# A change to a kernel

A Trainium2 kernel in raw Bass. Each change is traced through the code before it is run; then its result is given, and at the end why.

## The inputs

The reference program's inputs, by name, type and shape:

~~~text
x: float32 [50000, 96]
src: int32 [25000]
dst: int32 [25000]
edge_attr_4: float32 [25000, 4]
L0_gnn_W: float32 [2, 96, 384]
L0_gnn_att_src: float32 [2, 4, 96]
L0_gnn_att_dst: float32 [2, 4, 96]
L0_gnn_bias: float32 [2, 96]
L0_gnn_gamma: float32 [2, 96]
L0_gnn_beta: float32 [2, 96]
L1_gnn_W: float32 [96, 96]
L1_gnn_att_src: float32 [4, 24]
L1_gnn_att_dst: float32 [4, 24]
L1_gnn_bias: float32 [96]
L1_gnn_gamma: float32 [96]
L1_gnn_beta: float32 [96]
L2_gnn_W1: float32 [96, 96]
L2_gnn_b1: float32 [96]
L2_gnn_W2: float32 [96, 96]
L2_gnn_b2: float32 [96]
L3_gnn_W_node: float32 [96, 96]
L3_gnn_b_node: float32 [96]
L3_gnn_g_node: float32 [96]
L3_gnn_beta_node: float32 [96]
L3_gnn_W_edge: float32 [4, 96]
L3_gnn_b_edge: float32 [96]
L3_gnn_g_edge: float32 [96]
L3_gnn_beta_edge: float32 [96]
L3_gnn_W_msg: float32 [288, 96]
L3_gnn_b_msg: float32 [96]
L3_gnn_g_msg: float32 [96]
L3_gnn_beta_msg: float32 [96]
~~~

## The kernel

This version passes the check below. Parts that the changes do not touch are left out, as marked.

~~~python
from contextlib import ExitStack
import concourse.bass as bass
from concourse import mybir
F32 = mybir.dt.float32
I32 = mybir.dt.int32
ALU = mybir.AluOpType
ACT = mybir.ActivationFunctionType
AX = mybir.AxisListType
N = 50000
E = 25000
D = 96
H = 4
DH = D // H
P = 125
NT = N // P
ET = E // P
K = 8
HALF = K // 2
NSTEP = NT // K
ESTEP = ET // K
ROW = D + 2 * H
AGG = D + 1
SPARE = 2 * K * P
CLEAR = (N + SPARE) // P // 16
# ... lines 25 to 31 stand in the diff
    class Signal:
        def __init__(self, name):
            self.sem = whole.enter_context(nc.semaphore(name))
            self.base = 0
        def at(self, count):
            return self.base + count
    def signal(name):
        if name not in signals:
            signals[name] = Signal(name)
        return signals[name]
    class Chain:
        def __init__(self, eng, sig, per, step=0):
            self.eng, self.sig, self.per, self.step, self.k = eng, sig, per, step, 0
        def link(self, ins):
            self.k += 1
            ins.then_inc(self.sig.sem, 1)
            self.eng.wait_ge(self.sig.sem, self.sig.at(self.per * self.step + self.k))
        def done(self):
            assert self.k == self.per, (self.k, self.per)
    def steps(eng, n, body):
        peel = 4 - n % 2
        for s in range(peel):
            body(s, s % 2, s // 2, s if s < 2 else None)
        with eng.Fori(0, (n - peel) // 2) as i:
            body(2 * i + peel, peel % 2, i + peel // 2, None)
            body(2 * i + peel + 1, (peel + 1) % 2, i + (peel + 1) // 2, None)
    class Step:
        def __init__(self, i, c, U):
            self.i, self.c, self.U = i, c, U
# ... lines 61 to 66 stand in the diff
            return self.c >= n
    def pipeline(eng, n, stages, U=2):
        deep = max(lag for lag, _ in stages)
        peel = 4 + deep
        while (n - peel) % U:
            peel += 1
        for c in range(peel):
            for lag, emit in stages:
                if c >= lag:
                    emit(Step(None, c - lag, U))
        with eng.Fori(0, (n - peel) // U) as i:
            for u in range(U):
                for lag, emit in stages:
                    emit(Step(i, peel + u - lag, U))
        for c in range(n, n + deep):
            for lag, emit in stages:
                if c - lag < n:
                    emit(Step(None, c - lag, U))
    def dram(name, shape):
        return nc.dram_tensor(name, shape, F32, kind="Internal").ap()
    t_h0 = dram("t_h0", [N, ROW])
    t_x1 = dram("t_x1", [N, ROW])
    t_g = dram("t_g", [N, ROW])
# ... lines 90 to 97 left out
    d_nf = dram("d_nf", [N, AGG])
    t_agg = dram("t_agg", [N + SPARE, AGG])
    def rows(table, step, w=None):
# ... lines 101 to 106 left out
    def sbw(name, shape, dt=F32):
        return whole.enter_context(nc.sbuf_tensor(name, shape, dt))
    ident = sbw("ident", [128, 128])
# ... lines 110 to 115 left out
    same_f = sbw("same_f", [P, ET])
# ... lines 117 to 128 left out
    def prepare():
        with ExitStack() as ctx:
            def sb(name, shape, dt=F32):
                return ctx.enter_context(nc.sbuf_tensor(name, shape, dt))
# ... lines 133 to 135 left out
            last = sb("last", [P, ET])
# ... lines 137 to 143 left out
            turned = ctx.enter_context(nc.psum_tensor("turned", [P, 2, P], F32))
# ... lines 145 to 148 left out
            def _(sp):
                sp.dma_start(src_idx[:, :], A["src"].rearrange("(p t) -> p t", t=ET)).then_inc(s_ld.sem, 16)
                sp.dma_start(dst_idx[:, :], A["dst"].rearrange("(p t) -> p t", t=ET)).then_inc(s_ld.sem, 16)
                sp.wait_ge(s_pool.sem, s_pool.at(1))
                sp.dma_start(next_i[0:P - 1, :],
                             A["dst"].rearrange("(p t) -> p t", t=ET)[1:P, 0:1], allow_slow_non_contiguous=True).then_inc(s_nx.sem, 16)
# ... lines 155 to 206 left out
            def _(pe):
                pe.wait_ge(s_dve.sem, s_dve.at(14))
                pe.wait_ge(s_pool.sem, s_pool.at(3))
                pe.transpose(turned[:, 0, :], rep[:, 0, :], ident[0:P, 0:P])
                pe.transpose(turned[:, 1, :], rep[:, 1, :], ident[0:P, 0:P]).then_inc(s_pe.sem, 1)
# ... lines 212 to 216 left out
    def norm_stats(dve, link, x, bn, tmp, s_var):
        for k in range(K):
            ins = dve.bn_stats(bn[:, k, :], x[:, k, :])
# ... lines 220 to 229 left out
    def bn_coefficients(name, gram, n, gamma, beta, scale, shift, bias=None):
        with ExitStack() as ctx:
# ... lines 232 to 240 left out
            def _(sp):
                for k, v in [(0, gamma), (1, beta)] + ([(10, bias)] if bias is not None else []):
                    sp.dma_start(col[:, k:k + 1], v.rearrange("(d a) -> d a", a=1),
                                 allow_slow_non_contiguous=True).then_inc(s_ld.sem, 16)
            @block.vector
            def _(dve):
# ... lines 247 to 252 left out
                dve.tensor_tensor(col[:, 5:6], col[:, 3:4], col[:, 4:5], ALU.subtract).then_inc(s_var.sem, 1)
# ... lines 254 to 269 left out
            def _(act):
                act.wait_ge(s_var.sem, s_var.at(1))
                nc.scalar.activation(col[:, 5:6], col[:, 5:6], ACT.Sqrt, bias=eps_col[0:D, :]).then_inc(s_dev.sem, 1)
            @block.tensor
            def _(pe):
                pe.wait_ge(s_dve.sem, s_dve.at(n_link - 2))
                pe.transpose(wide[:, 0, :], rep[:, 0, :], ident[0:D, 0:D])
                pe.transpose(wide[:, 1, :], rep[:, 1, :], ident[0:D, 0:D]).then_inc(s_pe.sem, 1)
# ... lines 278 to 282 left out
    def gat_weights(name, wide, W, a_src, a_dst, heads, at_a, at_mean):
        width = W.shape[1]
        dh = width // heads
        with ExitStack() as ctx:
# ... lines 287 to 293 left out
            def _(sp):
                sp.dma_start(w[:, :, :], W.rearrange("c (h d) -> c h d", h=heads)).then_inc(s_ld.sem, 16)
                sp.dma_start(a[:, 0, :, :], a_src.partition_broadcast(D)).then_inc(s_ld.sem, 16)
                sp.dma_start(a[:, 1, :, :], a_dst.partition_broadcast(D)).then_inc(s_ld.sem, 16)
# ... lines 298 to 313 left out
    def node_phase(name, kind, loads, stores, width, weights, gat=None, held=None, bias=None, gamma=None,
# ... lines 315 to 318 left out
        U = 8 if kind == "layer" else 4
        deep = 2 if held is not None else 4
        normed = kind != "gat" and kind != "gcn"
# ... lines 322 to 324 left out
        with ExitStack() as ctx:
            def sb(nm, shape, dt=F32):
                return ctx.enter_context(nc.sbuf_tensor(f"{name}_{nm}", shape, dt))
            ins = [sb(f"in{j}", [P, deep, K, w]) for j, (_, w) in enumerate(loads)]
# ... lines 329 to 353 left out
            pT = ctx.enter_context(nc.psum_tensor(f"{name}_pT", [D, R_pT, 2, 512], F32))
# ... lines 355 to 357 left out
            s_w, s_set, s_front, s_pool = signal("weights"), signal("setup"), signal("front"), signal("pool_ready")
            s_var, s_dev, s_scale = signal("var_ready"), signal("dev_ready"), signal("scale_ready")
            s_var0, s_dev0, s_scale0 = signal("var0_ready"), signal("dev0_ready"), signal("scale0_ready")
            s_norm, s_h, s_tr, s_hT = signal("normed"), signal("h_ready"), signal("turned"), signal("hT_ready")
            s_mm, s_ev, s_ev2 = signal("product_ready"), signal("product_used"), signal("product_used2")
# ... lines 363 to 385 left out
                def _(dve):
                    dve.memset(hT[:, :, :, :], 1.0)
                    if kind == "last":
                        dve.memset(outs[2][:, :, :, :], 1.0)
                        dve.memset(zeros[:, :], 0.0)
                    if kind == "first":
                        dve.memset(blank[:, :, :], 0.0)
                    dve.memset(wide[:, :], 0.0).then_inc(s_set.sem, 1)
# ... lines 394 to 459 left out
            def _(dve):
# ... lines 461 to 464 left out
                def front(t):
# ... lines 466 to 506 left out
                def scale(t):
# ... lines 508 to 548 left out
            def _(act):
# ... lines 550 to 553 left out
                def apply(t, j, x, y, func, ready, done):
                    act.wait_ge(ready.sem, ready.at(t.s + 1))
                    for k in range(K):
                        last = nc.scalar.activation(y[:, k, 0:D], x[:, k, 0:D], func,
                                                    scale=tmp[:, t.c % R_tmp, j, 5, k:k + 1], bias=tmp[:, t.c % R_tmp, j, 6, k:k + 1])
# ... lines 559 to 601 left out
            def _(pe):
                def turn(t):
                    pe.wait_ge(s_h.sem, s_h.at(t.s + 1))
                    if t.after(R_pT):
                        pe.wait_ge(s_hT.sem, s_hT.at(t.s + 1 - R_pT))
                    for k in range(K):
                        last = pe.transpose(pT[:, t.c % R_pT, k // HALF, (k % HALF) * P:(k % HALF + 1) * P],
                                            buf_h(t)[:, k, 0:D], ident[0:P, 0:P])
                    last.then_inc(s_tr.sem, 1)
                def product(t):
# ... lines 612 to 707 left out
    def aggregate_phase(name, held, with_count, gram):
        with ExitStack() as ctx:
# ... lines 710 to 717 left out
            def _(sp):
                def load(t):
# ... lines 720 to 724 left out
                    sp.dma_start(held[:, bass.ds(t.s * K, K), :], rows(d_y, t.s)).then_inc(s_y[t.c % 4].sem, 16)
# ... lines 726 to 728 left out
            def _(dve):
                dve.memset(zeros[:, :], 0.0).then_inc(s_z.sem, 1)
                def add(t):
                    dve.wait_ge(s_y[t.c % 4].sem, s_y[t.c % 4].at(16 * (t.turn(4) + 1)))
                    dve.wait_ge(s_c[t.c % 4].sem, s_c[t.c % 4].at(16 * (t.turn(4) + 1)))
                    if with_count:
                        dve.tensor_copy(count[:, bass.ds(t.s * K, K)], c[:, t.c % 4, :, D]).then_inc(s_dve.sem, 1)
# ... lines 736 to 745 left out
            def _(act):
                def keep(t):
                    act.wait_ge(s_h.sem, s_h.at(t.s + 1))
                    nc.scalar.copy(held[:, bass.ds(t.s * K, K), :], c[:, t.c % 4, :, 0:D]).then_inc(s_cp.sem, 1)
                pipeline(act, NSTEP, [(0, keep)], 4)
                if with_count:
                    act.wait_ge(s_one.sem, s_one.at(1))
                    nc.scalar.activation(dinv[:, :], dinv[:, :], ACT.Sqrt).then_inc(s_root.sem, 1)
            @block.tensor
            def _(pe):
                pe.wait_ge(s_z.sem, s_z.at(1))
                gram_edge(pe, gram, zeros, True)
                def add_up(t):
                    pe.wait_ge(s_h.sem, s_h.at(t.s + 1))
                    gram_step(pe, gram, c[:, t.c % 4]).then_inc(s_st.sem, 1)
                pipeline(pe, NSTEP, [(0, add_up)], 4)
                gram_edge(pe, gram, zeros, False)
# ... lines 763 to 773 left out
    def gather_step(pool, chain, s, parts):
        for idx, ring_idx, _, _, _, _ in parts:
            ins = pool.tensor_copy(ring_idx, idx[:, bass.ds(s * K, K)])
            chain.k += 1
            ins.then_inc(chain.sig.sem, 1)
        pool.wait_ge(chain.sig.sem, chain.sig.at(chain.per * s + chain.k))
        pool.nop(nofuse=True)
        for _, ring_idx, table, ring, w, sig in parts:
# ... lines 782 to 784 left out
    def scatter_step(pool, chain, ring_idx, sums, sig, step):
        chain.link(pool.tensor_copy(ring_idx, out_idx[:, bass.ds(step * K, K)]))
        pool.nop(nofuse=True)
        for k in range(K):
            pool.indirect_dma_start(out=t_agg, out_offset=GATHER(ap=ring_idx[:, k:k + 1], axis=0),
                                    in_=sums[:, k, :], in_offset=None).then_inc(sig.sem, 16)
    def run_sums(dve, chain, s, b, ks, sums, same, msg, s_m):
        for k in ks:
            prev = sums[:, b, k - 1, :] if k else sums[:, 1 - b, K - 1, :]
            ins = dve.scalar_tensor_tensor(sums[:, b, k, :], prev, same[:, b, k:k + 1], msg[:, k, :],
# ... lines 795 to 797 left out
            else:
                ins.then_inc(s_m.sem, 1)
                dve.wait_ge(s_m.sem, s_m.at(s + 1))
# ... lines 801 to 808 left out
            def _(pe):
                pe.matmul(pc[:, :], mask_f[:, :], tail, start=True, stop=True).then_inc(s_pe.sem, 1)
            @block.vector
            def _(dve):
                dve.wait_ge(s_pe.sem, s_pe.at(1))
                dve.tensor_copy(carry[:, :], pc[:, :]).then_inc(s_dve.sem, 1)
                dve.wait_ge(s_g.sem, s_g.at(16))
                dve.wait_ge(s_dve.sem, s_dve.at(1))
                dve.tensor_tensor(row[:, 1, :], row[:, 0, :], carry[:, :], ALU.add).then_inc(s_dve.sem, 1)
            @block.gpsimd
            def _(pool):
                pool.indirect_dma_start(out=row[:, 0, :], out_offset=None, in_=t_agg,
                                        in_offset=GATHER(ap=fix_idx[:, :], axis=0)).then_inc(s_g.sem, 16)
                pool.wait_ge(s_dve.sem, s_dve.at(2))
                pool.nop(nofuse=True)
                pool.indirect_dma_start(out=t_agg, out_offset=GATHER(ap=fix_idx[:, :], axis=0), in_=row[:, 1, :],
                                        in_offset=None).then_inc(s_s.sem, 16)
                pool.wait_ge(s_s.sem, s_s.at(16))
# ... lines 827 to 830 left out
    def softmax(name, e, e_self, alpha, factor):
        with ExitStack() as ctx:
            def sb(nm, shape):
                return ctx.enter_context(nc.sbuf_tensor(f"{name}_{nm}", shape, F32))
# ... lines 835 to 837 left out
            turned = ctx.enter_context(nc.psum_tensor(f"{name}_turned", [P, 2, 512], F32))
            summed = ctx.enter_context(nc.psum_tensor(f"{name}_summed", [P, 2, H], F32))
# ... lines 840 to 843 left out
            def _(dve):
# ... lines 845 to 868 left out
                c.link(dve.tensor_tensor(e_self, e_self, fw[:, :, :], ALU.subtract))
                dve.wait_ge(s_exp.sem, s_exp.at(1))
                c.link(scans(e, same_f, same_b, ALU.mult, ALU.add, 0.0))
                dve.tensor_copy(ends[:, 0, :], fw[:, :, ET - 1])
# ... lines 873 to 875 left out
                c.link(scans(e, same_f, same_b, ALU.mult, ALU.add, carry))
                c.link(dve.tensor_tensor(den[:, :, :], fw[:, :, :], bw[:, :, :], ALU.add))
                c.link(dve.tensor_tensor(den[:, :, :], den[:, :, :], e, ALU.subtract))
                c.link(dve.scalar_tensor_tensor(den[:, :, :], den[:, :, :], 1e-16, e_self, ALU.add, ALU.add))
                c.link(dve.reciprocal(den[:, :, :], den[:, :, :]))
                c.link(dve.scalar_tensor_tensor(alpha, e, factor, den[:, :, :], ALU.mult, ALU.mult))
                c.done()
            @block.scalar
            def _(act):
                act.wait_ge(s_dve.sem, s_dve.at(9))
                nc.scalar.activation(e, e, ACT.Exp)
                nc.scalar.activation(e_self, e_self, ACT.Exp).then_inc(s_exp.sem, 1)
            @block.tensor
            def _(pe):
                pe.wait_ge(s_dve.sem, s_dve.at(3))
                for j in range(2):
                    for h in range(H):
                        last = pe.transpose(turned[:, j, h * P:(h + 1) * P], rep[:, j, h, :], ident[0:P, 0:P])
                last.then_inc(s_pe.sem, 1)
                pe.wait_ge(s_dve.sem, s_dve.at(11))
                pe.matmul(summed[:, 0, :], mask_f[:, :], ends[:, 0, :], start=True, stop=True)
                pe.matmul(summed[:, 1, :], mask_b[:, :], ends[:, 1, :], start=True, stop=True).then_inc(s_pe.sem, 1)
        s_dve.base += n_link
        s_pe.base += 2
        s_exp.base += 1
    def gat_edges(name, table, W):
# ... lines 902 to 908 stand in the diff
                xd = ctx.enter_context(nc.sbuf_tensor(f"{name}_xd", [P, 2, K, ROW], F32))
# ... lines 910 to 915 stand in the diff
                    def body(s, b, q, first):
                        if first is None:
                            pool.wait_ge(s_used.sem, s_used.at(s - 1))
                        gather_step(pool, Chain(pool, s_pool, 2, s), s,
                                    [(src_idx, idx[:, b, 0, :], table, xs[:, b], ROW, s_g[0][b]),
                                     (dst_idx, idx[:, b, 1, :], table, xd[:, b], ROW, s_g[1][b])])
                    steps(pool, ESTEP, body)
                @block.vector
                def _(dve):
                    def body(s, b, q, first):
# ... lines 926 to 938 stand in the diff
            s_pool.base += 2 * ESTEP
            s_used.base += ESTEP
            softmax(name, e[:, :, :], e_self[:, :, :], alpha[:, :, :], 1.0 / H if W is not None else 1.0)
            sums = sbo("sums", [P, 2, K, AGG])
            with ExitStack() as ctx:
                def sb(nm, shape, dt=F32):
# ... lines 945 to 963 stand in the diff
                @block.gpsimd
                def _(pool):
                    def body(s, b, q, first):
                        pool.wait_ge(s_m.sem, s_m.at(s + 1))
                        scatter_step(pool, Chain(pool, s_pool, 1, s), idx[:, b, :], sums[:, b], s_sc[b], s)
                    steps(pool, ESTEP, body)
                    pool.wait_ge(s_sc[0].sem, s_sc[0].at(16 * K * ((ESTEP + 1) // 2)))
# ... lines 971 to 977 stand in the diff
                        c = Chain(dve, s_dve, links, s)
                        at = bass.ds(s * K, K)
                        c.link(dve.tensor_copy(al[:, b, :, :], alpha[:, :, at].rearrange("p h k -> p k h")))
# ... lines 981 to 1045 stand in the diff
            s_dve.base += links * ESTEP
            s_m.base += ESTEP
            s_set.base += 1
# ... lines 1049 to 1058 stand in the diff
            def sb(nm, shape, dt=F32):
                return ctx.enter_context(nc.sbuf_tensor(f"{name}_{nm}", shape, dt))
            sums = sb("sums", [P, 2, K, AGG])
            x = sb("x", [P, 2, K, AGG])
            same = sb("same", [P, 2, K])
            idx = sb("idx", [P, 2, 2, K], I32)
            s_g = [signal(f"gather_a{b}") for b in range(2)]
            s_sc = [signal(f"scatter_{b}") for b in range(2)]
            s_pool, s_dve, s_m, s_set = signal("pool_chain"), signal("dve_chain"), signal("sums_ready"), signal("setup")
            links = 1 + (K - 1)
            with nc.Block() as block:
                @block.gpsimd
                def _(pool):
                    pool.wait_ge(s_set.sem, s_set.at(1))
                    pool.nop(nofuse=True)
                    def body(s, b, q, first):
                        c = Chain(pool, s_pool, 2, s)
                        c.k = 0 if first == 0 else -1
                        gather_step(pool, c, s, [(src_idx, idx[:, b, 0, :], table, x[:, b], D, s_g[b])])
                        if first != 0:
                            pool.wait_ge(s_m.sem, s_m.at(s))
                            scatter_step(pool, c, idx[:, 1 - b, 1, :], sums[:, 1 - b], s_sc[1 - b], s - 1)
                    steps(pool, ESTEP, body)
                    pool.wait_ge(s_m.sem, s_m.at(ESTEP))
                    b = (ESTEP - 1) % 2
                    c = Chain(pool, s_pool, 2, ESTEP)
                    c.k = -1
                    scatter_step(pool, c, idx[:, b, 1, :], sums[:, b], s_sc[b], ESTEP - 1)
                    pool.wait_ge(s_sc[0].sem, s_sc[0].at(16 * K * ((ESTEP + 1) // 2)))
                    pool.wait_ge(s_sc[1].sem, s_sc[1].at(16 * K * (ESTEP // 2)))
                @block.vector
                def _(dve):
# ... lines 1091 to 1093 left out
                    dve.memset(x[:, :, :, :], 1.0).then_inc(s_set.sem, 1)
                    dve.wait_ge(s_set.sem, s_set.at(1))
                    def body(s, b, q, first):
                        c = Chain(dve, s_dve, links, s)
                        c.link(dve.tensor_copy(same[:, b, :], same_f[:, bass.ds(s * K, K)]))
                        dve.wait_ge(s_g[b].sem, s_g[b].at(16 * K * (q + 1)))
                        if first is None:
                            dve.wait_ge(s_sc[b].sem, s_sc[b].at(16 * K * q))
                        run_sums(dve, c, s, b, range(K), sums, same, x[:, b], s_m)
                        c.done()
# ... lines 1104 to 1108 left out
                    def _(sp):
                        mlp.load(sp)
                    @block.scalar
                    def _(act):
                        mlp.features(act)
                    @block.tensor
                    def _(pe):
                        mlp.products(pe)
# ... lines 1117 to 1125 left out
    class EdgeMlp:
        def __init__(self, ctx, name, wmsg):
            def sb(nm, shape, dt=F32):
                return ctx.enter_context(nc.sbuf_tensor(f"{name}_{nm}", shape, dt))
# ... lines 1130 to 1140 left out
            pT = ctx.enter_context(nc.psum_tensor(f"{name}_pT", [4, 2, 512], F32))
            pY = ctx.enter_context(nc.psum_tensor(f"{name}_pY", [D, 2, 512], F32))
            pC = ctx.enter_context(nc.psum_tensor(f"{name}_pC", [AGG, D], F32))
            s_ld, s_now, s_tr, s_hT = signal("mlp_load"), signal("h_ready"), signal("turned"), signal("hT_ready")
            s_mm, s_ev, s_dve, s_dev = signal("product_ready"), signal("product_used"), signal("mlp_chain"), signal("mlp_dev")
            s_pe, s_set, s_acc = signal("mlp_done"), signal("mlp_setup"), signal("squared")
            def load(sp):
                column = lambda v: v.rearrange("(d a) -> d a", a=1)
                sp.dma_start(attr[:, :, :], A["edge_attr_4"].rearrange("(p t) c -> p t c", t=ET)).then_inc(s_ld.sem, 16)
# ... lines 1150 to 1154 left out
                sp.dma_start(bm[D:AGG, :], row1(A["L3_gnn_b_msg"])).then_inc(s_ld.sem, 16)
            def prepare_shift(dve):
                dve.memset(shift[:, :], 0.0).then_inc(s_set.sem, 1)
            def coefficients(dve):
                dve.wait_ge(s_set.sem, s_set.at(1))
# ... lines 1160 to 1175 left out
            def features(act):
                act.wait_ge(s_ld.sem, s_ld.at(16 * 7))
                def step(t):
                    nc.scalar.copy(now[:, t.b], attr[:, bass.ds(t.s * K, K), :]).then_inc(s_now.sem, 1)
                    for h in range(2):
                        act.wait_ge(s_tr.sem, s_tr.at(2 * t.s + h + 1))
                        if t.after(2):
                            act.wait_ge(s_mm.sem, s_mm.at(2 * (t.s - 1)))
                        nc.scalar.copy(aT[:, t.b, h, :], pT[:, h, 0:HALF * P]).then_inc(s_hT.sem, 1)
                    for h in range(2):
                        act.wait_ge(s_mm.sem, s_mm.at(2 * t.s + h + 1))
                        if t.after(1) or h:
                            act.wait_ge(s_acc.sem, s_acc.at(2 * t.s + h))
                        nc.scalar.activation(r[:, h, :], pY[:, h, 0:HALF * P], ACT.Relu, bias=cols[:, 0:1],
                                             accum_out=acc[:, 0, bass.ds(2 * t.s + h, 1)]).then_inc(s_ev.sem, 1)
                        act.wait_ge(s_ev.sem, s_ev.at(2 * t.s + h + 1))
                        nc.scalar.activation(r2[:, :], r[:, h, :], ACT.Square,
                                             accum_out=acc[:, 1, bass.ds(2 * t.s + h, 1)]).then_inc(s_acc.sem, 1)
# ... lines 1194 to 1197 left out
            def products(pe):
                pe.wait_ge(s_ld.sem, s_ld.at(16 * 7))
                def step(t):
                    pe.wait_ge(s_now.sem, s_now.at(t.s + 1))
                    for h in range(2):
                        if t.after(1):
                            pe.wait_ge(s_hT.sem, s_hT.at(2 * t.s))
# ... lines 1205 to 1207 left out
                        last.then_inc(s_tr.sem, 1)
                    for h in range(2):
                        pe.wait_ge(s_hT.sem, s_hT.at(2 * t.s + h + 1))
                        if t.after(1):
                            pe.wait_ge(s_ev.sem, s_ev.at(2 * t.s))
                        pe.matmul(pY[:, h, 0:HALF * P], we[:, :], aT[:, t.b, h, :], start=True,
                                  stop=True).then_inc(s_mm.sem, 1)
# ... lines 1215 to 1228 left out
    def message_edges(name, wmsg, gram):
        with ExitStack() as ctx:
            def sb(nm, shape, dt=F32):
                return ctx.enter_context(nc.sbuf_tensor(f"{name}_{nm}", shape, dt))
# ... lines 1233 to 1241 left out
            msg = sb("msg", [P, 2, K, AGG])
            zeros = sb("zeros", [P, AGG])
            sums = sb("sums", [P, 2, K, AGG])
            same = sb("same", [P, 2, K])
# ... lines 1246 to 1251 left out
            s_sc = [signal(f"scatter_{b}") for b in range(2)]
            s_pool, s_dve, s_m, s_set = signal("pool_chain"), signal("dve_chain"), signal("sums_ready"), signal("setup")
            s_ld, s_now, s_ta, s_aT = signal("load_a0"), signal("h_ready"), signal("turned"), signal("hT_ready")
            s_ea, s_f, s_tx, s_xT = signal("edge_product"), signal("features"), signal("rows_turned"), signal("rows_ready")
            s_mm, s_relu, s_st = signal("product_ready"), signal("normed"), signal("summed")
            links = 1 + (K - 1)
            with nc.Block() as block:
                @block.sync
                def _(sp):
                    sp.dma_start(attr[:, :, :], A["edge_attr_4"].rearrange("(p t) c -> p t c", t=ET))\
                        .then_inc(s_ld.sem, 16)
                    sp.dma_start(we[:, :], A["L3_gnn_W_edge"]).then_inc(s_ld.sem, 16)
                    sp.dma_start(be[:, :], A["L3_gnn_b_edge"].rearrange("(d a) -> d a", a=1),
                                 allow_slow_non_contiguous=True).then_inc(s_ld.sem, 16)
                    for j in range(2):
                        sp.dma_start(w[:, j, :], A["L3_gnn_W_msg"][j * D:(j + 1) * D, :]).then_inc(s_ld.sem, 16)
                @block.gpsimd
                def _(pool):
# ... lines 1270 to 1276 left out
                    def scatter(t):
                        pool.wait_ge(s_m.sem, s_m.at(t.s + 1))
# ... lines 1279 to 1282 left out
                    pool.wait_ge(s_sc[0].sem, s_sc[0].at(16 * K * ((ESTEP + 1) // 2)))
                    pool.wait_ge(s_sc[1].sem, s_sc[1].at(16 * K * (ESTEP // 2)))
                @block.vector
                def _(dve):
# ... lines 1287 to 1289 left out
                    dve.memset(msg[:, :, :, :], 1.0).then_inc(s_set.sem, 1)
                    dve.wait_ge(s_set.sem, s_set.at(1))
                    def rows_back(t):
                        for j in range(2):
                            dve.wait_ge(s_tx.sem, s_tx.at(2 * t.s + j + 1))
                            if t.after(1):
                                dve.wait_ge(s_mm.sem, s_mm.at(t.s))
                            dve.tensor_copy(xT[:, j], pX[:, j, :, 0:HALF * P]).then_inc(s_xT.sem, 1)
                    def run(t):
# ... lines 1299 to 1301 left out
                        if t.after(2):
                            dve.wait_ge(s_sc[t.b].sem, s_sc[t.b].at(16 * K * t.q))
# ... lines 1304 to 1307 left out
                def _(act):
                    act.wait_ge(s_ld.sem, s_ld.at(80))
                    act.wait_ge(s_set.sem, s_set.at(1))
                    def features(t):
                        nc.scalar.copy(now[:, t.b], attr[:, bass.ds(t.s * K, K), :]).then_inc(s_now.sem, 1)
                        for j in range(2):
                            act.wait_ge(s_ta.sem, s_ta.at(2 * t.s + j + 1))
                            nc.scalar.copy(aT[:, j, :], pA[0:4, 0:HALF * P]).then_inc(s_aT.sem, 1)
                            act.wait_ge(s_ea.sem, s_ea.at(2 * t.s + j + 1))
                            if t.after(1):
                                act.wait_ge(s_mm.sem, s_mm.at(t.s))
# ... lines 1319 to 1330 left out
                def _(pe):
# ... lines 1332 to 1346 left out
                    def turn(t):
# ... lines 1348 to 1355 left out
                    def product(t):
# ... lines 1357 to 1385 left out
    def last_sum(name):
        with ExitStack() as ctx:
            def sb(nm, shape, dt=F32):
                return ctx.enter_context(nc.sbuf_tensor(f"{name}_{nm}", shape, dt))
# ... lines 1390 to 1393 left out
            s_dve, s_ev, s_pool = signal("dve_chain"), signal("product_used"), signal("pool_ready")
# ... lines 1395 to 1448 left out
            def _(sp):
                sp.dma_start(out, src).then_inc(s.sem, 16)
                sp.wait_ge(s.sem, s.at(16))
# ... lines 1452 to 1461 left out
    def gram_bank(ctx, name):
        return ctx.enter_context(nc.psum_tensor(name, [D, AGG], F32))[:, :]
# ... lines 1464 to 1535 left out
~~~

## The check

Each version is built for the chip and then run in the instruction-level simulator with its race detector on. The run must end, and the outputs must be finite and agree with the reference within bounds. A version can fail by a data race, a semaphore race, a deadlock, NaN or inf, wrong values, a read of memory that it has not written, or a refusal by the build. The simulator fills memory that was never written with NaN and refuses most reads of bytes that still belong to an earlier tile.

## Change 1, to the kernel above

~~~diff
--- before.py
+++ after.py
@@ -25,7 +25,7 @@
 BIG = 1.0e30
 EPS = 1e-5
 SLOPE = 0.2
-DEBUG = "zz"
+DEBUG = None
 def build(nc, A, out):
     whole = ExitStack()
     signals = {}
@@ -61,6 +61,9 @@
             self.b = c % 2
             self.s = c if i is None else U * i + c
             self.q = self.turn(2)
+        @property
+        def before(self):
+            return Step(self.i, self.c - 1, self.U)
         def turn(self, R):
             return self.c // R if self.i is None else (self.U // R) * self.i + self.c // R
         def after(self, n):
@@ -902,7 +905,10 @@
         with ExitStack() as outer:
             def sbo(nm, shape, dt=F32):
                 return outer.enter_context(nc.sbuf_tensor(f"{name}_{nm}", shape, dt))
-            z = sbo("z", [P, ET, D])
+            if W is None:
+                z = sbo("z", [P, ET, D])
+            else:
+                zT = sbo("zT", [D, 2 * ESTEP, HALF * P])
             e, e_self, alpha = sbo("e", [P, H, ET]), sbo("es", [P, H, ET]), sbo("alpha", [P, H, ET])
             with ExitStack() as ctx:
                 xs = ctx.enter_context(nc.sbuf_tensor(f"{name}_xs", [P, 2, K, ROW], F32))
@@ -910,6 +916,10 @@
                 idx = ctx.enter_context(nc.sbuf_tensor(f"{name}_idx", [P, 2, 2, K], I32))
                 s_g = [[signal(f"gather_{c}{b}") for b in range(2)] for c in "ab"]
                 s_pool, s_used = signal("pool_chain"), signal("inputs_used")
+                s_tr, s_hT = signal("turned"), signal("hT_ready")
+                if W is not None:
+                    zr = ctx.enter_context(nc.sbuf_tensor(f"{name}_zr", [P, 2, K, D], F32))
+                    pT = ctx.enter_context(nc.psum_tensor(f"{name}_pT", [D, 2, 2, 512], F32))
                 block = ctx.enter_context(nc.Block())
                 @block.gpsimd
                 def _(pool):
@@ -926,13 +936,37 @@
                         for sg in s_g:
                             dve.wait_ge(sg[b].sem, sg[b].at(16 * K * (q + 1)))
                         at = bass.ds(s * K, K)
-                        dve.tensor_tensor(z[:, at, :], xs[:, b, :, 0:D], xd[:, b, :, 0:D], ALU.subtract)
+                        if W is not None and first is None:
+                            dve.wait_ge(s_tr.sem, s_tr.at(s - 1))
+                        dve.tensor_tensor(z[:, at, :] if W is None else zr[:, b], xs[:, b, :, 0:D], xd[:, b, :, 0:D], ALU.subtract)
                         dve.tensor_tensor(e[:, :, at], xs[:, b, :, D:D + H].rearrange("p k h -> p h k"),
                                           xd[:, b, :, D + H:ROW].rearrange("p k h -> p h k"), ALU.add)
                         dve.tensor_tensor(e_self[:, :, at], xd[:, b, :, D:D + H].rearrange("p k h -> p h k"),
                                           xd[:, b, :, D + H:ROW].rearrange("p k h -> p h k"),
                                           ALU.add).then_inc(s_used.sem, 1)
                     steps(dve, ESTEP, body)
+                if W is not None:
+                    @block.tensor
+                    def _(pe):
+                        def turn(t):
+                            pe.wait_ge(s_used.sem, s_used.at(t.s + 1))
+                            if t.after(2):
+                                pe.wait_ge(s_hT.sem, s_hT.at(t.s - 1))
+                            for k in range(K):
+                                last = pe.transpose(pT[:, t.b, k // HALF, (k % HALF) * P:(k % HALF + 1) * P],
+                                                    zr[:, t.b, k, :], ident[0:P, 0:P])
+                            last.then_inc(s_tr.sem, 1)
+                        pipeline(pe, ESTEP, [(0, turn)])
+                    @block.scalar
+                    def _(act):
+                        def keep(t):
+                            act.wait_ge(s_tr.sem, s_tr.at(t.s + 1))
+                            nc.scalar.copy(zT[:, bass.ds(2 * t.s, 2), :],
+                                           pT[:, t.b, :, 0:HALF * P]).then_inc(s_hT.sem, 1)
+                        pipeline(act, ESTEP, [(0, keep)])
+            if W is not None:
+                s_tr.base += ESTEP
+                s_hT.base += ESTEP
             for sg in s_g:
                 sg[0].base += 16 * K * ((ESTEP + 1) // 2)
                 sg[1].base += 16 * K * (ESTEP // 2)
@@ -945,19 +979,17 @@
                     return ctx.enter_context(nc.sbuf_tensor(f"{name}_{nm}", shape, dt))
                 idx = sb("sidx", [P, 2, K], I32)
                 al = sb("al", [P, 2, K, H])
-                msg = sb("msg", [P, K, AGG])
-                same = sb("same", [P, 2, K])
+                msg = sb("msg", [P, 2, K, AGG])
+                same = sb("same", [P, 4, K])
                 s_sc = [signal(f"scatter_{b}") for b in range(2)]
                 s_pool, s_dve, s_m, s_set = signal("pool_chain"), signal("dve_chain"), signal("sums_ready"), signal("setup")
                 s_zc, s_tr, s_hT, s_mm = signal("h_ready"), signal("turned"), signal("hT_ready"), signal("product_ready")
-                s_ev, s_w = signal("product_used"), signal("weights")
+                s_ev, s_w, s_al, s_part = signal("product_used"), signal("weights"), signal("front"), signal("normed")
                 if W is not None:
-                    zc = sb("zc", [P, 2, K, D])
-                    zT = sb("zT", [D, 2, 2, HALF * P])
+                    zc = sb("zc", [D, 2, 2, HALF * P])
                     w = sb("w", [D, H * D])
-                    pT = ctx.enter_context(nc.psum_tensor(f"{name}_pT", [D, 2, 512], F32))
-                    pY = ctx.enter_context(nc.psum_tensor(f"{name}_pY", [P, 4, 512], F32))
-                    links = 2 + (K // 2) * (H - 1) + (K - 1)
+                    pY = ctx.enter_context(nc.psum_tensor(f"{name}_pY", [P, K, 512], F32))
+                    links = 2 * (H - 2) + (K - 1)
                 else:
                     links = 2 + 1 + (K - 1)
                 block = ctx.enter_context(nc.Block())
@@ -971,7 +1003,7 @@
                     pool.wait_ge(s_sc[1].sem, s_sc[1].at(16 * K * (ESTEP // 2)))
                 @block.vector
                 def _(dve):
-                    dve.memset(msg[:, :, :], 1.0)
+                    dve.memset(msg[:, :, :, :], 1.0)
                     dve.memset(sums[:, :, :, :], 0.0).then_inc(s_set.sem, 1)
                     dve.wait_ge(s_set.sem, s_set.at(1))
                     def body(s, b, q, first):
@@ -981,65 +1013,105 @@
                         c.link(dve.tensor_copy(same[:, b, :], same_f[:, at]))
                         if first is None:
                             dve.wait_ge(s_sc[b].sem, s_sc[b].at(16 * K * q))
-                        if W is None:
-                            c.link(dve.tensor_tensor(
-                                msg[:, :, 0:D].rearrange("p k (h c) -> p k h c", h=H),
-                                z[:, at, :].rearrange("p k (h c) -> p k h c", h=H),
-                                al[:, b, :, :].unsqueeze(3).broadcast_to([P, K, H, DH]), ALU.mult))
-                            run_sums(dve, c, s, b, range(K), sums, same, msg, s_m)
+                        c.link(dve.tensor_tensor(
+                            msg[:, b, :, 0:D].rearrange("p k (h c) -> p k h c", h=H),
+                            z[:, at, :].rearrange("p k (h c) -> p k h c", h=H),
+                            al[:, b, :, :].unsqueeze(3).broadcast_to([P, K, H, DH]), ALU.mult))
+                        run_sums(dve, c, s, b, range(K), sums, same, msg[:, b], s_m)
+                        c.done()
+                    def gates(t):
+                        at = bass.ds(t.s * K, K)
+                        dve.tensor_copy(al[:, t.b, :, :], alpha[:, :, at].rearrange("p h k -> p k h"))
+                        dve.tensor_copy(same[:, t.c % 4, :], same_f[:, at]).then_inc(s_al.sem, 1)
+                    def one_sum(c, t, k):
+                        if k == 0:
+                            if t.after(1):
+                                dve.wait_ge(s_m.sem, s_m.at(t.s))
+                            if t.after(2):
+                                dve.wait_ge(s_sc[t.b].sem, s_sc[t.b].at(16 * K * t.q))
                         else:
-                            for j in range(K // 2):
-                                dve.wait_ge(s_mm.sem, s_mm.at((K // 2) * s + j + 1))
-                                for h in range(H):
-                                    for k in (2 * j, 2 * j + 1):
-                                        y, a = pY[:, k % 4, h * D:(h + 1) * D], al[:, b, k, h:h + 1]
-                                        if h == 0:
-                                            ins = dve.tensor_scalar(msg[:, k, 0:D], y, a, None, ALU.mult)
-                                        else:
-                                            ins = dve.scalar_tensor_tensor(msg[:, k, 0:D], y, a, msg[:, k, 0:D],
-                                                                           ALU.mult, ALU.add)
-                                    if h < H - 1:
-                                        c.link(ins)
-                                ins.then_inc(s_ev.sem, 1)
-                                dve.wait_ge(s_ev.sem, s_ev.at((K // 2) * s + j + 1))
-                                run_sums(dve, c, s, b, (2 * j, 2 * j + 1), sums, same, msg, s_m)
-                        c.done()
-                    steps(dve, ESTEP, body)
+                            dve.wait_ge(s_dve.sem, c.before)
+                        prev = sums[:, t.b, k - 1, :] if k else sums[:, 1 - t.b, K - 1, :]
+                        ins = dve.scalar_tensor_tensor(sums[:, t.b, k, :], prev, same[:, t.c % 4, k:k + 1],
+                                                       msg[:, t.b, k, :], ALU.mult, ALU.add)
+                        if k < K - 1:
+                            c.k += 1
+                            ins.then_inc(s_dve.sem, 1)
+                            c.before = s_dve.at(c.per * c.step + c.k)
+                        else:
+                            ins.then_inc(s_m.sem, 1)
+                    def heads(t):
+                        c = Chain(dve, s_dve, links, t.s)
+                        c.k = 0 if t.c == 0 else -(HALF - 1)
+                        dve.wait_ge(s_al.sem, s_al.at(t.s + 1))
+                        for g in range(2):
+                            ago = (t, 0) if g else (t.before, HALF) if t.c else None
+                            c.before = s_dve.at(c.per * c.step + c.k) if t.c or g else None
+                            dve.wait_ge(s_part.sem, s_part.at(2 * t.s + g + 1))
+                            for h in range(1, H):
+                                for k in range(g * HALF, (g + 1) * HALF):
+                                    ins = dve.scalar_tensor_tensor(
+                                        msg[:, t.b, k, 0:D], pY[:, k, h * D:(h + 1) * D], al[:, t.b, k, h:h + 1],
+                                        msg[:, t.b, k, 0:D], ALU.mult, ALU.add)
+                                if h < H - 1:
+                                    c.k += 1
+                                    ins.then_inc(s_dve.sem, 1)
+                                    head = s_dve.at(c.per * c.step + c.k)
+                                    if ago:
+                                        one_sum(c, ago[0], ago[1] + h - 1)
+                                    dve.wait_ge(s_dve.sem, head)
+                                else:
+                                    ins.then_inc(s_ev.sem, 1)
+                            if ago:
+                                one_sum(c, ago[0], ago[1] + 2)
+                                one_sum(c, ago[0], ago[1] + 3)
+                            dve.wait_ge(s_ev.sem, s_ev.at(2 * t.s + g + 1))
+                    if W is None:
+                        steps(dve, ESTEP, body)
+                    else:
+                        pipeline(dve, ESTEP, [(0, gates), (1, heads)], 4)
+                        c = Chain(dve, s_dve, links, ESTEP)
+                        c.k = -(HALF - 1)
+                        c.before = s_dve.at(c.per * c.step + c.k)
+                        for k in range(HALF, K):
+                            one_sum(c, Step(None, ESTEP - 1, 4), k)
+                        dve.wait_ge(s_m.sem, s_m.at(ESTEP))
                 if W is not None:
                     @block.sync
                     def _(sp):
                         sp.dma_start(w[:, :], W).then_inc(s_w.sem, 16)
                     @block.scalar
                     def _(act):
-                        def body(s, b, q, first):
-                            nc.scalar.copy(zc[:, b, :, :], z[:, bass.ds(s * K, K), :]).then_inc(s_zc.sem, 1)
-                            for r in range(2):
-                                act.wait_ge(s_tr.sem, s_tr.at(2 * s + r + 1))
-                                if first is None:
-                                    act.wait_ge(s_mm.sem, s_mm.at((K // 2) * (s - 1)))
-                                nc.scalar.copy(zT[:, b, r, :], pT[:, r, 0:HALF * P]).then_inc(s_hT.sem, 1)
-                        steps(act, ESTEP, body)
+                        act.wait_ge(s_set.sem, s_set.at(1))
+                        def fetch(t):
+                            if t.after(2):
+                                act.wait_ge(s_mm.sem, s_mm.at(2 * (t.s - 1)))
+                            nc.scalar.copy(zc[:, t.b], zT[:, bass.ds(2 * t.s, 2), :]).then_inc(s_zc.sem, 1)
+                        def head0(t):
+                            act.wait_ge(s_al.sem, s_al.at(t.s + 1))
+                            if t.after(2):
+                                act.wait_ge(s_m.sem, s_m.at(t.s - 1))
+                            for g in range(2):
+                                act.wait_ge(s_mm.sem, s_mm.at(2 * t.s + g + 1))
+                                for k in range(g * HALF, (g + 1) * HALF):
+                                    last = nc.scalar.activation(msg[:, t.b, k, 0:D], pY[:, k, 0:D], ACT.Copy,
+                                                                scale=al[:, t.b, k, 0:1])
+                                last.then_inc(s_part.sem, 1)
+                        pipeline(act, ESTEP, [(0, fetch), (1, head0)])
                     @block.tensor
                     def _(pe):
                         pe.wait_ge(s_w.sem, s_w.at(16))
-                        def body(s, b, q, first):
-                            pe.wait_ge(s_zc.sem, s_zc.at(s + 1))
-                            for r in range(2):
-                                pe.wait_ge(s_hT.sem, s_hT.at(2 * s))
-                                for k in range(HALF):
-                                    last = pe.transpose(pT[:, r, k * P:(k + 1) * P], zc[:, b, r * HALF + k, :],
-                                                        ident[0:P, 0:P])
-                                last.then_inc(s_tr.sem, 1)
-                            for j in range(K // 2):
-                                pe.wait_ge(s_hT.sem, s_hT.at(2 * s + j // 2 + 1))
-                                if first != 0 or j > 0:
-                                    pe.wait_ge(s_ev.sem, s_ev.at((K // 2) * s + j - 1))
-                                for k in (2 * j, 2 * j + 1):
-                                    last = pe.matmul(pY[:, k % 4, 0:H * D],
-                                                     zT[:, b, k // HALF, (k % HALF) * P:(k % HALF + 1) * P], w[:, :],
+                        def product(t):
+                            pe.wait_ge(s_zc.sem, s_zc.at(t.s + 1))
+                            for g in range(2):
+                                if t.after(1):
+                                    pe.wait_ge(s_ev.sem, s_ev.at(2 * (t.s - 1) + g + 1))
+                                for k in range(g * HALF, (g + 1) * HALF):
+                                    last = pe.matmul(pY[:, k, 0:H * D],
+                                                     zc[:, t.b, g, (k % HALF) * P:(k % HALF + 1) * P], w[:, :],
                                                      start=True, stop=True)
                                 last.then_inc(s_mm.sem, 1)
-                        steps(pe, ESTEP, body)
+                        pipeline(pe, ESTEP, [(0, product)])
             s_sc[0].base += 16 * K * ((ESTEP + 1) // 2)
             s_sc[1].base += 16 * K * (ESTEP // 2)
             s_pool.base += ESTEP
@@ -1049,10 +1121,10 @@
             if W is not None:
                 s_w.base += 16
                 s_zc.base += ESTEP
-                s_tr.base += 2 * ESTEP
-                s_hT.base += 2 * ESTEP
-                s_mm.base += (K // 2) * ESTEP
-                s_ev.base += (K // 2) * ESTEP
+                s_al.base += ESTEP
+                s_part.base += 2 * ESTEP
+                s_mm.base += 2 * ESTEP
+                s_ev.base += 2 * ESTEP
             close_segments(name + "_close", sums[:, (ESTEP - 1) % 2, K - 1, :])
     def gcn_edges(name, table, mlp=None):
         with ExitStack() as ctx:
~~~

### Trace

1. Hunks in order.
 - `DEBUG` becomes None.
 - `Step.before` is added.
 - `z` stays only for `W is None`; otherwise `zT` is [96, 50, 500].
 - Phase one gains `zr` [125,2,8,96], `pT` [96,2,2,512] and signals "turned" and "hT_ready".
 - Phase one's vector body writes `zr` and waits on `s_tr`. PE `turn` and ACT `keep` are new, and both bases grow by ESTEP.
 - Phase two has `msg` with 2 slots, `same` with 4, `zc` as [96,2,2,500], `pY` with 8 banks, and signals "front" and "normed". `links` changes.
 - The vector stream is rewritten as `gates`, `one_sum` and `heads`. ACT becomes `fetch` and `head0`, PE becomes `product`, and the bases change.

2. `DEBUG` and `Step`. No printed line reads `DEBUG`, so nothing is claimed there. `after` is `self.c >= n`. Inside a Fori the smallest lagged c is 4, so `before` has c = 3. It keeps i and U, giving s = 4i+3 and slots 3%2 and 3%4, all correct. `t.before` is used only if `t.c` is nonzero.

3. Space. `z` was 200*96*4 = 76800 bytes and `zT` is 50*500*4 = 100000. Phase one adds e, es and alpha 9600, xs and xd 13312, and zr 6144: about 129 KB. Phase two is 100000 + 9600 + sums 6208 + zc 8000 + w 1536 + msg 6208, about 132 KB. The Trainium skill's SBUF page gives about 208 KiB usable. An [125,400,96] held tensor (153600) could not have coexisted with the old `z`, so it is not live here. Ample room.

4. PSUM. Phase one's `pT` is 4 banks. Phase two's `pY` is 8*2048 = 16384 bytes, the whole of PSUM, where 6 banks were used before. Is anything else live? Phase one's `pT` belongs to the closed `ctx`, softmax's tensors are in its own stack, and no printed PSUM tensor is in `whole`. A `gram_bank` held by a caller would break this. The calls are left out and `gat_edges` takes no gram argument, so the printed lines show no conflict.

5. Phase one, `zr`. `steps` peels 3, so s=2 is the first with `first` None and waits `s_tr` >= 1, meaning turn(0) has read slot 0. In general the wait s-1 covers turn(s-2). PE waits `s_used` >= s+1. That increment sits on the third vector instruction, while `zr` is written by the first. VectorE is strict FIFO, and softmax hands over `e` by a later increment in the same way. Closed.

6. Phase one, `pT`. turn(t) waits `s_hT` >= t-1, so keep(t-2) has read the same two banks. keep waits `s_tr` >= t+1. Pipeline with n=25 and U=2: peel 4 becomes 5 because 21 is odd, then 10 trips reach c=24. keep(24) writes rows 48 and 49. Shapes: in [125,96], identity [125,125], out [96,125]; 4*125 = 500 columns in one bank. Row 2s+k//4, column (k%4)*125 matches what `product` later reads.

7. Phase two, chain counts. links = 2*2+7 = 11. heads(0): g=0 gives 2 increments, g=1 gives 2+4, total 8. heads(1) starts at 11-3 = 8, adds 4 head links, 3 from sums 4..6 and 4 from sums 0..3, and ends at 19 = 22-3. After heads(24): 275-3 = 272. The epilogue starts at 275-3, adds 3 and ends at 275, equal to `links * ESTEP`. For U=4, peel is 5 with 5 trips, and the tail emits heads(24).

8. Does `c.before` name the previous sum? At g=0 of heads(t) it is the last value issued, which is sum 3 of t-1, since sums 2 and 3 are issued after the last head link. Later `one_sum` calls reset it after their own increment, and the head links do not touch it. Sum 7 increments `s_m`, and sum 0 of t waits `s_m` >= t. The waits for `head` name an older value while a sum may be outstanding; increments from one FIFO engine arrive in order.

9. `msg`. head0(t) writes slot b after `s_m` >= t-1, when all sums of t-2 are done. heads waits `s_part` >= 2t+g+1, then h=1,2 are each separated by `head`. h=3 increments `s_ev`, waited at the end of g. Sums 0..3 of t run in g=1, after `s_ev` 2t+1 was waited; sums 4..7 run in the next heads, after 2t+2. Column D keeps the memset 1.0, which ACT's `s_set` wait orders.

10. `al` and `same`. gates(t) overwrites al[t.b] after heads(t-2) was issued. That call waited both `s_part` values, so ACT has finished with it, and `s_ev`, so vector's own reads are done. gates(t) precedes heads(t-1), which still reads same of t-1 and t-2; with four slots, t replaces t-4, long finished. The read after write is covered by `s_al` >= t+1 on both engines.

11. PSUM banks in phase two. PE writes group g and increments `s_mm`. ACT reads columns 0:96 and increments `s_part`. Vector reads the other heads and increments `s_ev`. PE waits `s_ev` >= 2(t-1)+g+1 before rewriting. Each bank passes in sequence, and group 0 and group 1 use disjoint banks, so no collision of the kind the Trainium skill's PSUM page describes.

12. `zc`. fetch(t) waits `s_mm` >= 2(t-1), so product(t-2) is finished. product(t) waits `s_zc` >= t+1.

13. Can it lock? ACT order is fetch(t), head0(t-1). head0(t-1) needs product(t-1), which needs `s_ev` of t-2, hence heads(t-2), hence head0(t-2), issued earlier. It also needs `s_al` from gates(t-1), after heads(t-2), and `s_m` >= t-2 from g=0 of heads(t-2). That sum needs no later ACT work. Sum 0's scatter wait 128*q needs scatters of t-2, released by `s_m` >= t-1, already incremented in g=0. No cycle.

14. Operands. The `activation` copy reads PSUM with an SBUF [P,1] scale; ScalarE takes per-partition scales. `scalar_tensor_tensor` has one PSUM tensor input, within the one-input limit. The matmul is [96,125] by [96,384], under 512 columns.

15. Bases: `s_al` and `s_zc` 25; `s_part`, `s_mm`, `s_ev` 50; `s_tr`, `s_hT` 25 from phase one only. All equal the increments counted. With `W is None`, links is 10 = al, same, product and 7 sums; `z` exists, and `body` touches it only when called.

16. No fault is found. The riskiest new access is ACT's write of `msg[:, t.b, k, 0:D]`, closed by `act.wait_ge(s_m.sem, s_m.at(t.s - 1))`. The eight-bank `pY` is the residual risk, since the callers are unseen. The forecast is a pass.

Verdict before the run: it passes the check (chance of passing: 83 in 100).

### Result

The version passed the check.

## Why change 1 passed

A near version deadlocked:

~~~text
DeadlockException: Deadlock detected!
simulate(): machine quiescent with 50 timeline(s) still parked — deadlock:
  core 0 I-1896: parked on SemWait { wait: SyncWait { sync_type: semaphore, id: 147, ant_name: Some("sums_ready"), wait_mode: sem_ge_imm, wait_value: Some(1), wait_reg: None }, receive_overhead_ns: 35 }
  core 0 I-2126: parked on SemWait { wait: SyncWait { sync_type: semaphore, id: 103, ant_name: Some("dve_chain"), wait_mode: sem_ge_imm, wait_value: Some(202), wait_reg: None }, receive_overhead_ns: 7 }
[cut]
~~~

From that version to this one:

~~~diff
--- before.py
+++ after.py
@@ -26,5 +26,5 @@
 EPS = 1e-5
 SLOPE = 0.2
-DEBUG = "edges0"
+DEBUG = None
 def build(nc, A, out):
     whole = ExitStack()
@@ -990,5 +990,5 @@
                     w = sb("w", [D, H * D])
                     pY = ctx.enter_context(nc.psum_tensor(f"{name}_pY", [P, K, 512], F32))
-                    links = 2 * (H - 1) + (K - 1)
+                    links = 2 * (H - 2) + (K - 1)
                 else:
                     links = 2 + 1 + (K - 1)
~~~

The place that could most easily break is the hand-counted `dve_chain`. Each step increments it four times for heads (h = 1 and 2 in both groups) and seven times for sums; the eighth sum increments `s_m`. That is 11, exactly `links = 2 * (H - 2) + (K - 1)`. The h = 3 instruction goes to `s_ev`, so it must not be counted. heads(0) makes 8 increments, and heads(1) starts from 11 - 3 = 8.

The near version had `2 * (H - 1) + (K - 1)` = 13. Its heads(1) takes `c.before` as base + 13 - 3 = base + 10. After 8 increments and one head link the semaphore holds base + 9, so `dve.wait_ge(s_dve.sem, c.before)` ahead of sum 4 never passes. Sum 7 of step 0 is then never issued, and `s_m` never rises. The message agrees: a wait on "sums_ready" for 1, likely the Pool's `pool.wait_ge(s_m.sem, s_m.at(s + 1))`, and one on "dve_chain" for 202, likely this wait. That would put the base at 192, which the left-out counts do not let anyone confirm.

The rule comes from the code: the per-step stride in a wait must equal the increments issued per step.

On a chip. No chip run of this version is shown, and a pass in the simulator leaves that open.

The trace in hindsight. The forecast was right. Step 7 decided it: it recounts 8, 19 and 272 correctly and ends at 275, with the stride of 11 that the near version got wrong. Step 13 has one false phrase: "`s_al` from gates(t-1), after heads(t-2)". With `[(0, gates), (1, heads)]`, gates(t-1) is issued just before heads(t-2), after heads(t-3). The absence of a cycle still holds. Step 5 leans partly on softmax doing "the same way". Steps 3 and 4 infer from left-out callers that no held tensor or other PSUM tensor is live; the build's acceptance settles the space doubt.

To carry over. When increments of a hand-counted semaphore are moved to other semaphores or carried into the next step, recount those issued in the first, a middle and the last step against the stride and start offset used in the waits.
